# A change to a kernel

A Trainium2 kernel in Tile. Each change is traced through the code before it is run; then its result is given, and at the end why.

## The inputs

From the reference program:

~~~python
kernel_name = 'mk_decoder_preln_d2_seqx_r8_4de48b'
~~~

The reference program's inputs, by name, type and shape:

~~~text
x: float32 [64, 64, 256]
ctx_512: float32 [64, 64, 64]
L0_attn_norm_scale: float32 [256]
L0_attn_in_proj_w: float32 [256, 1284]
L0_attn_conv_weight: float32 [4, 512]
L0_attn_conv_bias: float32 [512]
L0_attn_A_log: float32 [4]
L0_attn_dt_bias: float32 [4]
L0_attn_D: float32 [512]
L0_attn_out_proj_w: float32 [512, 256]
L0_xattn_Wq: float32 [2048, 256]
L0_xattn_w_kc_q: float32 [16, 128, 192]
L0_xattn_w_kc_kv: float32 [16, 128, 64]
L0_xattn_W_qr: float32 [16, 192, 64]
L0_xattn_W_kr: float32 [16, 64, 64]
L0_xattn_Wo: float32 [256, 2048]
L0_ffn_Wr: float32 [256, 7]
L0_ffn_br: float32 [7]
L0_ffn_gate_bias: float32 [7]
L0_ffn_Wup: float32 [7, 256, 256]
L0_ffn_bup: float32 [7, 256]
L0_ffn_Wgate: float32 [7, 256, 256]
L0_ffn_bgate: float32 [7, 256]
L0_ffn_Wdown: float32 [7, 256, 256]
L0_ffn_bdown: float32 [7, 256]
L0_ffn_Wsu: float32 [256, 256]
L0_ffn_bsu: float32 [256]
L0_ffn_Wsg: float32 [256, 256]
L0_ffn_bsg: float32 [256]
L0_ffn_Wsd: float32 [256, 256]
L0_ffn_bsd: float32 [256]
L1_attn_time_decay: float32 [256]
L1_attn_time_first: float32 [256]
L1_attn_time_mix_key: float32 [1, 1, 256]
L1_attn_time_mix_value: float32 [1, 1, 256]
L1_attn_time_mix_receptance: float32 [1, 1, 256]
L1_attn_Wk: float32 [256, 256]
L1_attn_Wv: float32 [256, 256]
L1_attn_Wr: float32 [256, 256]
L1_attn_Wo: float32 [256, 256]
L1_ffn_gate_w: float32 [64, 256]
L1_ffn_mask_up_w: float32 [8, 256, 8]
L1_ffn_gate_proj_w: float32 [8, 176, 256]
L1_ffn_up_proj_w: float32 [8, 176, 256]
L1_ffn_down_proj_w: float32 [8, 256, 176]
L1_ffn_inv_map: int32 [8, 8]
~~~

## The kernel

This version passes the check below. Parts that the changes do not touch are left out, as marked.

~~~python
import concourse.bass as bass
import concourse.tile as tile
from concourse import mybir
F32 = mybir.dt.float32
I32 = mybir.dt.int32
AF = mybir.ActivationFunctionType
ALU = mybir.AluOpType
AX = mybir.AxisListType
PSUM = bass.MemoryType.PSUM
P = 128
D = 256
TB = 512
NT = TB // P
S = 64
NB = TB // S
HB = NB // 2
HT = TB // 2
# ... lines 18 to 20 left out
NBLK = 8
# ... lines 22 to 26 left out
ET = 256
SLOTS = NBLK * TB
ET_PER_E = NBLK * TB // ET
# ... lines 30 to 33 left out
def bc(ap, axis, n):
    ap = ap.unsqueeze(axis)
    shape = list(ap.shape)
    shape[axis] = n
    return ap.to_broadcast(shape)
class Engine:
    def __init__(self, plan, name, engine):
        self.plan, self.name, self.real = plan, name, engine
# ... lines 42 to 49 left out
class Plan:
    ROOM, SOON, LAST = "room", "soon", 1000
# ... lines 52 to 58 left out
        self.use, self.rings, self.marks = {}, {}, {}
        self.banks, self.bank_of, self.first_at = [], {}, {}
        self.table, self.now, self.end, self.end_dma = None, 0.0, 0.0, 0.0
# ... lines 62 to 92 left out
    def enter(self, engine, op, a, kw):
# ... lines 94 to 126 left out
        end = start + t + (170 if engine == "tensor" else 0)
        if "dma" in op:
            n = min(self.columns(x) * int(x.shape[0]) for x in aps)
            self.moved = max(self.moved, end) + 4 * n / 260
            end = self.moved + 2000
        self.use[name] = [r for r in self.use[name] if not (lo <= r[0] and r[1] <= hi)] + [[lo, hi, end, end, engine]]
# ... lines 133 to 141 left out
    def mark(self, *key):
        self.marks[key] = max(self.end, self.end_dma, self.now)
    def take(self):
        return self.banks.pop(0)[1]
    def give(self, *tiles):
        for t in tiles:
            self.banks.append((max(max(u[2], u[3]) for u in self.use[t.name]), self.bank_of.pop(t.name)))
        self.banks.sort()
    def spawn(self, stream, at=0.0, rank=None, n=0):
        self.count += 1
        self.queue.append((max(at, self.start), self.rank if rank is None else rank, self.count, stream, n))
# ... lines 153 to 157 left out
    def begin(self, item):
        at, rank, count, stream, n = item
        if n:
            at = max(at, self.banks[n - 1][0])
        return max(at, self.free.get(self.first_at.get(self.place(stream)), 0.0)), rank, count
    def play(self, streams, fillers=()):
        self.queue, self.held, self.count, self.start = [], [], 0, min(self.free.values())
# ... lines 165 to 170 left out
        while self.held or any(id(x[3]) not in waiting for x in self.queue):
            ready = [x for x in self.queue if x[4] <= len(self.banks)]
            if not ready:
                raise RuntimeError(f"streams wait for {[(h[1], h[4]) for h in self.held][:8]}")
# ... lines 175 to 195 left out
class Net:
    def __init__(self, tc, io):
        self.tc, self.io = tc, io
        self.nc = self.plan = Plan(tc.nc)
        self.give = self.plan.give
        self.wpools = {}
    def pool(self, name, side, bufs=1):
        return self.tc.alloc_tile_pool(name=name, bufs=bufs, side=side, reuse_waits="tile")
    def load(self, out, in_):
        self.nc.sync.dma_start(out, in_)
    def setup(self):
        nc, io = self.nc, self.io
        self.cp = self.tc.alloc_tile_pool(name="const", bufs=1, side="left")
# ... lines 209 to 211 left out
        self.ident = self.cp.tile([P, P], F32, name="ident")
# ... lines 213 to 224 left out
    def mm(self, shape, name):
        i = self.plan.take()
        t = self.pp.tile(shape, F32, tag=f"bank{i}", bufs=1, name=name)
        self.plan.bank_of[t.name] = i
        return t
    def open_psum(self, n):
        self.plan.banks = [(0.0, i) for i in range(n)]
        self.pp = self.tc.alloc_tile_pool(name="psum", bufs=1, space=PSUM, reuse_waits="tile")
# ... lines 233 to 246 left out
    def neg_mean_times(self, wk, mv, rs, tag="ln_nm"):
# ... lines 248 to 256 left out
        ps = self.mm([P, 2, HT], name)
# ... lines 258 to 261 left out
    def add_to_x(self, n, ps):
        self.nc.vector.tensor_add(self.x[:, n], self.x[:, n], ps)
    def w_ssm(self, side):
        nc, io = self.nc, self.io
        wp = self.pool("w_ssm", side)
# ... lines 267 to 269 left out
        vec = wp.tile([P, 26], F32, name="ssm_vec")
# ... lines 271 to 294 left out
        def t(n):
            return wk.tile(list(raw.shape), F32, tag="sp_" + n, bufs=1, name="sp_" + n)
# ... lines 297 to 311 left out
    def ssm_front(self, wk, w, n, f):
        nc, te, v, gp = self.nc, self.nc.tensor, self.nc.vector, self.nc.gpsimd
        mark, spawn = self.plan.mark, self.plan.spawn
        n0 = 2 * n
# ... lines 316 to 333 left out
        ps = self.turned(h, "sf_hT_ps")
# ... lines 335 to 337 left out
        hT = wk.tile([P, 2, HT], F32, tag="sf_hT", bufs=1, name="sf_hT")
# ... lines 339 to 368 left out
        def gate(q):
            yield [1]
            pg = proj(q * P, (q + 1) * P)
# ... lines 372 to 398 left out
            bct = f["bc"] = wk.tile([P, 2, HT], F32, tag="sf_bc", bufs=2, name="sf_bc")
# ... lines 400 to 410 left out
    def after(*marks):
        return [m for m in marks if isinstance(m, int) or m[1] >= 0]
    def ssm_tile(self, wk, w, n, t, f):
        nc, te, v, gp = self.nc, self.nc.tensor, self.nc.vector, self.nc.gpsimd
        tok = slice(t * P, (t + 1) * P)
# ... lines 416 to 448 left out
        py = self.mm([P, 4, P], "py")
# ... lines 450 to 467 left out
        wp = self.pool("w_xattn", side)
# ... lines 469 to 482 left out
        nc, te, io = self.nc, self.nc.tensor, self.io
# ... lines 484 to 502 left out
        py = self.mm([96, 2, 4, S], "xp_py")
# ... lines 504 to 532 left out
    def xattn_front(self, wk, w, n, f):
        nc, te, v, gp = self.nc, self.nc.tensor, self.nc.vector, self.nc.gpsimd
        mark = self.plan.mark
# ... lines 536 to 555 left out
        ps = self.mm([P, HB, P], "kvT_ps")
# ... lines 557 to 566 left out
        ps = self.turned(h, "xn_hT_ps")
        yield
        hT = wk.tile([P, 2, HT], F32, tag="xn_hT", bufs=1, name="xn_hT")
# ... lines 570 to 588 left out
    def xattn_tile(self, wk, w, n, t, f):
        nc, te, v, gp = self.nc, self.nc.tensor, self.nc.vector, self.nc.gpsimd
        yield self.after(("q", n, 0), ("q", n, 1), ("att", n - 1, t))
        p = wk.tile([P, 16, S], F32, tag="p", bufs=2, name="p")
        mx = wk.tile([P, 16], F32, tag="mx", bufs=2, name="mx")
        for g in range(2):
            yield [1]
            hs = slice(8 * g, 8 * g + 8)
            sc = self.mm([P, 8, S], "sc")
# ... lines 598 to 643 left out
    def w_moe(self, side):
        wp = self.pool("w_moe", side)
        nc, io = self.nc, self.io
# ... lines 647 to 652 left out
        w["before"] = wp.tile([P, P], F32, name="moe_before")
# ... lines 654 to 664 left out
        w["at"] = wp.tile([P, NBLK, 2, NT], F32, name="moe_at")
# ... lines 666 to 682 left out
    def moe_front(self, wk, w, b):
        nc, te, v, gp = self.nc, self.nc.tensor, self.nc.vector, self.nc.gpsimd
        def t(n, s, bufs=1):
            return wk.tile(s, F32, tag="mr_" + n, bufs=bufs, name="mr_" + n)
# ... lines 687 to 694 left out
        hT = wk.tile([P, 2, TB], F32, tag="mr_hT", bufs=1, name="mr_hT")
        for c in range(2):
            yield [1]
            ps = self.mm([P, TB], "hT_ps")
            for i in range(NT):
                te.transpose(ps[:, i * P:(i + 1) * P], ha[0][:, i, c * P:(c + 1) * P], self.ident)
            yield
            (v.tensor_copy if c else nc.scalar.copy)(hT[:, c], ps)
            self.give(ps)
        yield
        self.load(self.hTd[b], hT)
        self.plan.mark("rows", b)
        nc.scalar.copy(ha[1][:, :, 0:D], ha[0][:, :, 0:D])
        yield [1]
        pl = self.mm([P, NT, 7], "pl")
        for i in range(NT):
            for c in range(2):
                te.matmul(pl[:, i], hT[:, c, i * P:(i + 1) * P], w["r"][:, c], start=c == 0, stop=c == 1)
        yield
        gate, bg, eq, s1 = t("gate", [P, NT, 7]), t("bg", [P, NT, 7]), t("eq", [P, NT, 7]), t("s1", [P, NT])
        oh = w["oh"][:, b]
        v.tensor_add(gate, pl, bc(w["br"], 1, NT))
        self.give(pl)
        v.tensor_add(bg, gate, bc(w["gb"], 1, NT))
        for k in range(2):
            v.tensor_reduce(s1, bg, AX.X, ALU.max)
            v.tensor_tensor(eq, bg, bc(s1, 2, 7), ALU.is_equal)
            v.tensor_mul(eq, eq, bc(w["rank"], 1, NT))
            v.tensor_reduce(s1, eq, AX.X, ALU.max)
            v.tensor_tensor(oh[:, k], eq, bc(s1, 2, 7), ALU.is_equal)
            if k == 0:
                v.scalar_tensor_tensor(bg, oh[:, 0], -3e38, bg, ALU.mult, ALU.add)
        yield
        both, run = t("both", [P, NT, 7]), w["run"][b % 2]
        v.tensor_add(both, oh[:, 0], oh[:, 1])
        v.tensor_copy(run[:, 0], w["total"])
        for i in range(NT):
            v.tensor_add(run[:, i + 1], run[:, i], both[:, i])
        w["total"] = run[:, NT]
        yield
        sel, g2, mx, s2 = t("sel", [P, 2, NT, 7]), t("g2", [P, 2, NT]), t("mx", [P, NT]), t("s2", [P, NT])
        v.tensor_mul(sel, oh, bc(gate, 1, 2))
        v.tensor_reduce(g2, sel, AX.X, ALU.add)
        v.tensor_tensor(mx, g2[:, 0], g2[:, 1], ALU.max)
        v.tensor_sub(g2, g2, bc(mx, 1, 2))
# ... lines 740 to 744 left out
        te.matmul(rk, w["before"], both, start=True, stop=False)
        te.matmul(rk, w["ones"], run[:, 0:NT], start=False, stop=True)
        yield
        slot = t("slot", [P, NT, 7])
        v.tensor_add(slot, rk, bc(w["slot"], 1, NT))
        self.give(rk)
        v.tensor_mul(sel, oh, bc(slot, 1, 2))
        at = w["at"][:, b]
        v.tensor_reduce(at, sel, AX.X, ALU.add)
        v.tensor_copy(w["slots"][:, b], at)
        v.tensor_add(s2, g2[:, 0], g2[:, 1])
        v.reciprocal(s2, s2)
        for k in range(2):
            v.tensor_mul(ha[k][:, :, D:D + 1].rearrange("p n o -> p (n o)"), g2[:, k], s2)
# ... lines 759 to 765 stand in the diff
        yield [("x", NBLK - 1)]
        for k in range(i * 8 * P, ROWS, 16 * P):
            self.load(w["hs"][k:k + 8 * P].rearrange("(p i) d -> p i d", i=8), bc(w["zero"], 1, 8))
            yield
        self.plan.mark("zeros", i)
    def moe_row(self, w, at, row):
        self.nc.gpsimd.memset(w["gap"], 0.0)
        s = self.nc.gpsimd.indirect_dma_start(w["hs"], bass.IndirectOffsetOnAxis(at, 0), row, None).ins
        self.tc.declare_no_dep(s, group="moe_rows", reason="slots differ")
        self.tc.add_to_no_dep_group("moe_rows", s)
        w["scatters"].append(s)
    def moe_tables(self, wk, w):
        nc, v = self.nc, self.nc.vector
        def t(n, s):
            return wk.tile(s, F32, tag="mt_" + n, bufs=1, name="mt_" + n)
        cnt = self.mm([P, 7], "cnt")
        nc.tensor.matmul(cnt, w["ones"], w["total"], start=True, stop=True)
        gt, n, end = t("gt", [P, 7, ET_PER_E]), t("n", [P, 7]), t("end", [P, 7])
        v.tensor_tensor(gt, bc(cnt, 2, ET_PER_E), bc(w["thr"], 1, 7), ALU.is_gt)
        self.give(cnt)
        v.tensor_reduce(n, gt, AX.X, ALU.add)
        v.tensor_tensor_scan(end, w["ones"][:, 0:7], n, 0.0, ALU.mult, ALU.add)
        past, st, tab = t("past", [1, MAXT, 7]), t("st", [1, MAXT]), t("tab", [1, 2, MAXT])
        v.tensor_tensor(past, bc(end[0:1], 1, MAXT), bc(w["num"], 2, 7), ALU.is_le)
        v.tensor_reduce(tab[:, 0], past, AX.X, ALU.add)
        v.tensor_mul(past, past, bc(n[0:1], 1, MAXT))
        v.tensor_reduce(st, past, AX.X, ALU.add)
        v.tensor_sub(st, w["num"], st)
        v.tensor_scalar(st, st, float(ET), None, ALU.mult)
        v.scalar_tensor_tensor(tab[:, 1], tab[:, 0], float(SLOTS), st, ALU.mult, ALU.add)
        w["tab"] = wk.tile([1, 2, MAXT], I32, tag="mt_int", bufs=1, name="mt_int")
        v.tensor_copy(w["tab"], tab)
        off, of, left = t("off", [P, 7]), t("of", [P, NBLK * 2 * NT, 7]), t("left", [P, NBLK * 2 * NT])
        v.tensor_sub(off, end, n)
        v.scalar_tensor_tensor(off, off, float(ET), w["slot"], ALU.mult, ALU.subtract)
        v.tensor_mul(of, w["oh"].rearrange("p b k t e -> p (b k t) e"), bc(off, 1, NBLK * 2 * NT))
        v.tensor_reduce(left, of, AX.X, ALU.add)
        v.tensor_add(left, left, w["at"].rearrange("p b k t -> p (b k t)"))
        v.tensor_copy(self.left.rearrange("p b k t -> p (b k t)"), left)
    def moe_mat(self, m, k):
        return m[:, k * 2 * D:(k + 1) * 2 * D].rearrange("p (c n) -> p c n", c=2)
    def moe_tile(self, wk, w, j):
        nc, te, v = self.nc, self.nc.tensor, self.nc.vector
        yield self.after(("tables", 0), ("tile", j - 6))
# ... lines 810 to 817 left out
        b = wk.tile([P, D], F32, tag="bias", bufs=6, name="bias")
        nc.sync.dma_start(m, self.io["moe_pack"][bass.ds(e, 1)].rearrange("o p n -> p (o n)"))
        nc.sync.dma_start(b, w["bias"][bass.ds(e, 1)].rearrange("o n -> (o n)").partition_broadcast(P))
        yield self.after(("made", j - 3), 1)
        ps = self.mm([P, 2, ET], "ht_ps")
        for c in range(2):
            for i in range(2):
                te.transpose(ps[:, c, i * P:(i + 1) * P], h[:, i, c * P:(c + 1) * P], self.ident)
        yield
        self.plan.mark("begun", j)
        hT = wk.tile([P, 2, ET], F32, tag="htT", bufs=3, name="htT")
        v.tensor_copy(hT, ps)
        self.give(ps)
        yield [1]
        ps = yield from self.expert(wk, m, hT, 3, False)
        y = wk.tile([P, 2, D], F32, tag="y", bufs=3, name="y")
        v.tensor_add(y, ps, bc(b, 1, 2))
        self.give(ps)
        yield
        for i in range(2):
            nc.scalar.activation(y[:, i], y[:, i], AF.Copy, scale=h[:, i, D:D + 1])
        self.plan.mark("made", j)
        yield
        nc.gpsimd.dma_start(self.ys[j * ET:(j + 1) * ET].rearrange("(i p) d -> p i d", p=P), y)
        self.plan.mark("tile", j)
# ... lines 843 to 854 stand in the diff
        for i in range(2):
            nc.scalar.activation(uT[:, i], pu[:, i], AF.Identity, bias=vec[:, i:i + 1])
        self.give(pu)
        yield room
# ... lines 859 to 865 stand in the diff
            nc.scalar.activation(gT[:, i], pg[:, i], AF.Silu, bias=vec[:, 2 + i:3 + i])
        self.give(pg)
        yield
        nc.vector.tensor_mul(gT, gT, uT)
        yield room
# ... lines 871 to 877 stand in the diff
        if m is not None:
            yield [Plan.ROOM]
            if ("begun", 0) in self.plan.marks:
                return
            self.shared_left.remove(n)
        yield self.after(("rows", n // 2), ("shared", n - 2))
        b = wk.tile([P, 2, 2, HT], F32, tag="hT", bufs=2, name="sh_hT")
# ... lines 885 to 891 stand in the diff
    def moe_phase(self, wk, w):
        self.ys = self.tc.dram_tile([MAXT * ET, D], F32, name="moe_ys")
        pack = wk.tile([P, PACK], F32, tag="shared", bufs=1, name="moe_shared")
        self.load(pack, self.io["moe_pack"][7])
        def tables():
            yield self.after(("route", NBLK - 1), 1)
            self.moe_tables(wk, w)
            self.plan.mark("tables", 0)
        self.shared_left = list(range(NH))
        with self.tc.manual_schedule():
# ... lines 902 to 913 stand in the diff
    def w_wkv(self, side):
        nc, io = self.nc, self.io
        wp = self.pool("w_wkv", side)
        w = dict(pool=wp)
        for n in "kvro":
            w[n] = wp.tile([P, 2, D], F32, name="wkv_" + n)
            self.load(w[n], io["L1_attn_W" + n].rearrange("(c p) n -> p c n", p=P))
        vec = wp.tile([P, 10], F32, name="wkv_vec")
        self.load(vec, io["wkv_vec"])
        w["td"], w["tf"], w["m"] = vec[:, 0:2], vec[:, 2:4], vec[:, 4:10].rearrange("p (j c) -> p j c", j=3)
        nc.scalar.activation(w["td"], w["td"], AF.Exp)
        nc.vector.tensor_scalar(w["td"], w["td"], -1.0, None, ALU.mult)
# ... lines 926 to 931 left out
    def wkv_padded(self, wk, n, fill, bufs=1):
# ... lines 933 to 935 left out
    def wkv_plain(self, wk, n, bufs=1):
        t = wk.tile([P, 2, HB * S], F32, tag="wk_" + n, bufs=bufs, name="wk_" + n)
        return t, t.rearrange("p c (b s) -> p (c b) s", s=S)
    def wkv_front(self, wk, w, n, f):
        nc, te, v, gp = self.nc, self.nc.tensor, self.nc.vector, self.nc.gpsimd
        n0 = 2 * n
        yield self.after(("collect", n), ("scan", n - 2), ("mixed", n - 1), ("ffn", n0 - WKV_LEAD))
        self.plan.mark("wkv", n)
        yield from self.norm(wk, n0, 2, "wn", f)
        rs, nm = f["rs"], f["nm"]
        h = self.normed(wk, n0, 2, rs, nm, "wk_h")
        yield [1]
        ps = self.turned(h, "wk_hT")
# ... lines 949 to 951 left out
        nc.scalar.copy(cur, ps.rearrange("p c (b s) -> p (c b) s", s=S))
        self.give(ps)
        yield
        _, d = self.wkv_plain(wk, "d")
        gp.tensor_sub(d, cur, prv)
        yield
        def mixed(j):
            t, tv = self.wkv_plain(wk, "mix", 2)
            for c in range(2):
                q = slice(c * HB, (c + 1) * HB)
                v.scalar_tensor_tensor(tv[:, q], d[:, q], w["m"][:, j, c:c + 1], prv[:, q], ALU.mult, ALU.add)
# ... lines 963 to 977 left out
        nc.scalar.copy(kp[:, :, 1:], seq(pk))
# ... lines 979 to 982 left out
        _, vs = self.wkv_plain(wk, "v", 2)
# ... lines 984 to 992 left out
    def wkv_scan(self, wk, w, n, f):
        nc, te, v, gp = self.nc, self.nc.tensor, self.nc.vector, self.nc.gpsimd
        n0 = 2 * n
        yield self.after(("mixed", n), ("scan", n - 1))
        NQ = 2 * HB
# ... lines 998 to 1001 left out
        mx = wk.tile([P, NQ, S + 1], F32, tag="wk_mx", bufs=1, name="wk_mx")
# ... lines 1003 to 1006 left out
        _, e1 = self.wkv_plain(wk, "e1")
        _, e2 = self.wkv_plain(wk, "e2")
# ... lines 1009 to 1032 left out
        dn = den[:, :, :S]
# ... lines 1034 to 1045 left out
        o, ov = self.wkv_plain(wk, "o")
# ... lines 1047 to 1057 left out
        nc, io = self.nc, self.io
        wp = self.pool("w_gqa", side)
# ... lines 1060 to 1076 left out
        nc, te, v, gp = self.nc, self.nc.tensor, self.nc.vector, self.nc.gpsimd
# ... lines 1078 to 1098 left out
    def gqa_turned(self, wk, qa, tag):
        yield [1]
        pq = self.mm([P, 4, P], "pq")
        for g in range(4):
            self.nc.tensor.transpose(pq[:, g], qa[:, g].rearrange("p k c -> p (k c)"), self.ident)
        yield
        qT = wk.tile([P, 4, P], F32, tag=tag, bufs=2, name=tag)
        self.nc.scalar.copy(qT, pq)
# ... lines 1107 to 1109 left out
    def gqa_tile(self, wk, w, n, f):
        nc, te, v, gp = self.nc, self.nc.tensor, self.nc.vector, self.nc.gpsimd
        t = n % NT
        yield self.after(("keys", n // NT), ("scan", n // 2), ("gqa", n - 2), ("ffn", n - GQA_LEAD))
        r_ = {}
        yield from self.norm(wk, n, 1, "gn", r_)
# ... lines 1116 to 1118 left out
        for g in range(4):
            gp.tensor_scalar(qa[:, g, :, 0:16].rearrange("p k (j d) -> p k j d", j=2), xg[:, g], r_["rs"], r_["nm"], ALU.mult, ALU.add)
        qT = yield from self.gqa_turned(wk, qa, "qT")
        sc = [self.mm([P, 4, 2, S], "sc") for _ in range(4)]
        for g in range(4):
            for k in range(4):
                r = slice(32 * k, 32 * k + 32)
                for j in range(2):
                    te.matmul(sc[k][j * S:(j + 1) * S, g], qT[r, g, j * S:(j + 1) * S], f["kb"][r, 2 * t + j], start=True, stop=True)
        yield
        for k in range(4):
            v.tensor_reduce(qa[:, :, k, 16:18], sc[k], AX.X, ALU.max, negate=True)
        self.give(*sc)
        qT = yield from self.gqa_turned(wk, qa, "qT2")
        ps = [self.mm([P, 2, 4, S], "st") for _ in range(4)]
        for j in range(2):
            for k in range(4):
                r = slice(32 * k, 32 * k + 32)
# ... lines 1137 to 1154 left out
        for g in range(4):
            te.transpose(po[:, g].rearrange("p k d -> p (k d)"), oT[:, g], self.ident)
        yield
        rc = wk.tile([P, 4, 8], F32, tag="rc", bufs=2, name="rc")
        v.reciprocal(rc, po[:, :, :, 8])
        at = wk.tile([P, D], F32, tag="at", bufs=2, name="at")
        v.tensor_mul(at.rearrange("p (k g d) -> p g k d", k=8, g=4), po[:, :, :, 0:8], bc(rc, 3, 8))
        self.give(po)
        yield
        gp.tensor_add(self.x[:, n], self.x[:, n], at)
        self.plan.mark("gqa", n)
    def w_ffn(self, side):
        nc, io = self.nc, self.io
# ... lines 1168 to 1187 stand in the diff
        v.tensor_scalar(w["at"], w["at"], row, None, ALU.is_equal)
        return w
    def load_ffn(self, w):
# ... lines 1191 to 1214 stand in the diff
        nc, te, v, gp = self.nc, self.nc.tensor, self.nc.vector, self.nc.gpsimd
        def t(n, s, bufs=1, tag=None):
            return wk.tile(s, F32, tag="fr_" + (tag or n), bufs=bufs, name="fr_" + n)
        group, f["n0"] = i, n0
        yield self.after(("gqa", n0 + nt - 1), ("gqa", n0 + nt - 2), ("routed", i - 1), ("ffn", self.before(i)), ("masks", 0)) + [("shared", n) for n in self.shared_left]
        yield from self.norm(wk, n0, nt, "fn", f)
        rs, nm = f["rs"], f["nm"]
        h = wk.tile([P, nt, D], F32, tag="fr_h", bufs=1, name="fr_h")
        for i in range(nt):
            gp.tensor_scalar(h[:, i], self.x[:, n0 + i], rs[:, i:i + 1], nm[:, i:i + 1], ALU.mult, ALU.add)
        yield
        hT = f["hT"] = wk.tile([P, 2, nt * P], F32, tag="hT", bufs=2, name="hT")
        for c in range(2):
            yield [1]
            ps = self.mm([P, nt * P], "hT_ps")
            for i in range(nt):
                te.transpose(ps[:, i * P:(i + 1) * P], h[:, i, c * P:(c + 1) * P], self.ident)
            yield
            (v.tensor_copy if c else nc.scalar.copy)(hT[:, c], ps)
            self.give(ps)
        yield [1]
        pl = self.mm([P, nt, S], "pl")
        for i in range(nt):
            for c in range(2):
                te.matmul(pl[:, i], hT[:, c, i * P:(i + 1) * P], w["r"][:, c], start=c == 0, stop=c == 1)
        yield
        s1, sc = t("s1", [P, nt]), t("sc", [P, nt, S], tag="A")
        v.tensor_reduce(s1, pl, AX.X, ALU.max)
        v.tensor_sub(sc, pl, bc(s1, 2, S))
        self.give(pl)
        yield
        nc.scalar.activation(sc, sc, AF.Exp)
        yield
        v.tensor_reduce(s1, sc, AX.X, ALU.add)
        v.reciprocal(s1, s1)
        v.tensor_mul(sc, sc, bc(s1, 2, S))
        yield
        m8, rest = t("m8", [P, nt, 8]), t("rest", [P, nt, S], tag="B")
        for i in range(nt):
            v.max(m8[:, i], sc[:, i])
            v.match_replace(rest[:, i], m8[:, i], sc[:, i], 0.0)
        v.tensor_sub(sc, sc, rest)
        yield [1]
        pt = self.mm([S, nt * P], "weT_ps")
        for i in range(nt):
            te.transpose(pt[:, i * P:(i + 1) * P], sc[:, i], self.ident)
        yield
        weT = t("weT", [S, nt * P])
        nc.scalar.copy(weT, pt)
        self.give(pt)
        yield [1]
        pf = self.mm([P, nt, S], "pf")
        for i in range(nt):
            te.matmul(pf[:, i], weT[:, i * P:(i + 1) * P], w["at"], start=True, stop=True)
        yield
# ... lines 1270 to 1277 stand in the diff
        v.tensor_reduce(mx, fl, AX.X, ALU.max)
        v.tensor_sub(fl, fl, bc(mx, 2, 8))
        yield
        nc.scalar.activation(fl, fl, AF.Exp)
# ... lines 1282 to 1353 stand in the diff
            for i in range(2):
                self.moe_collect(n // 2, k, 2 * (n % 2) + i)
                yield [Plan.SOON]
        self.plan.mark("collect", n)
    GROUPS = [(0, 2), (2, 2)] + [(n, NT) for n in range(NT, NBLK * NT, NT)]
    def before(self, i):
        return sum(self.GROUPS[i - 2]) - 1 if i > 1 else -1
    def layer1(self, wk, w_wkv, w_gqa, w_ffn):
        streams = [(0, x) for x in self.moe_rest(wk)] + [(1, x) for x in [self.load_ffn(w_ffn), self.prep_ffn(wk, w_ffn)]]
        fs = [{} for _ in range(NH + NBLK)]
        streams += [(n, self.collect(n)) for n in range(NH)]
        for n in range(NH):
            streams += [(n, self.wkv_front(wk, w_wkv, n, fs[n])), (n, self.wkv_scan(wk, w_wkv, n, fs[n]))]
        for b in range(NBLK):
            g = fs[NH + b]
            streams.append((2 * b, self.gqa_front(wk, w_gqa, b, g)))
            streams += [(2 * b + t // 2, self.gqa_tile(wk, w_gqa, NT * b + t, g)) for t in range(NT)]
# ... lines 1371 to 1377 stand in the diff
        streams = [(0, self.load_rest_of_x())] + [(0, self.prep_xattn(wk, w_xattn, g)) for g in range(4)]
        for n in range(NH):
            f, g = {}, {}
            streams.append((0, self.ssm_front(wk, w_ssm, n, f)))
            streams += [(0, self.ssm_tile(wk, w_ssm, n, t, f)) for t in range(2)]
            streams.append((0, self.xattn_front(wk, w_xattn, n, g)))
            streams += [(0, self.xattn_tile(wk, w_xattn, n, t, g)) for t in range(2)]
        streams += [(0, self.moe_front(wk, w_moe, b)) for b in range(NBLK - 1)] + [(0, self.moe_zeros(w_moe, i)) for i in range(2)]
        with self.tc.manual_schedule():
            self.plan.play(streams)
    def run(self):
        self.setup()
        self.ov = self.io["out"].rearrange("b s d -> (b s) d").rearrange("(n p) d -> p n d", p=P)
        w_ssm = self.w_ssm("right")
        self.plan.mark("x", 0)
# ... lines 1393 to 1395 left out
        wk = self.pool("work0", "right")
        self.layer0(wk, w_ssm, w_xattn, w_moe)
        for p in (wk, w_xattn["pool"], w_ssm["pool"], self.pp):
# ... lines 1399 to 1401 left out
        wk = self.pool("work1", "left")
        self.moe_phase(wk, w_moe)
        for p in (wk, w_moe["pool"], self.pp):
            p.release()
        w_ffn = self.w_ffn("left")
        self.open_psum(7)
        wk = self.pool("work2", "left")
        self.layer1(wk, w_wkv, w_gqa, w_ffn)
        for p in (wk, w_ffn["pool"], w_gqa["pool"], w_wkv["pool"], self.pp):
            p.release()
        self.cp.release()
def host_layout(inputs):
    import numpy as np
    a = {k: np.ascontiguousarray(np.asarray(v)) for k, v in inputs.items()}
    g = {}
    for k in ("x", "ctx_512", "L0_attn_in_proj_w", "L0_attn_dt_bias", "L0_attn_A_log", "L0_attn_out_proj_w", "L0_xattn_Wq",
              "L0_xattn_w_kc_kv", "L0_ffn_Wr", "L0_ffn_br", "L0_ffn_gate_bias", "L0_ffn_bdown", "L0_ffn_bsd",
              "L1_attn_Wk", "L1_attn_Wv", "L1_attn_Wr", "L1_attn_Wo", "L1_ffn_inv_map"):
        g[k] = a[k]
    def cols(*vs):
        return np.ascontiguousarray(np.concatenate([v.reshape(-1, P) for v in vs]).T)
    g["ssm_vec"] = cols(a["L0_attn_norm_scale"], a["L0_attn_conv_weight"], a["L0_attn_conv_bias"], a["L0_attn_D"])
    pack = [np.concatenate([a["L0_ffn_W" + n], a["L0_ffn_Ws" + n[0]][None]]).reshape(8, 2, P, D).transpose(0, 2, 1, 3).reshape(8, P, 2 * D)
            for n in ("up", "gate", "down")]
    pack += [np.concatenate([a["L0_ffn_b" + n], a["L0_ffn_bs" + n[0]][None]]).reshape(8, 2, P).transpose(0, 2, 1) for n in ("up", "gate")]
    g["moe_pack"] = np.concatenate(pack, 2)
    g["wkv_vec"] = cols(a["L1_attn_time_decay"], a["L1_attn_time_first"], a["L1_attn_time_mix_key"],
                        a["L1_attn_time_mix_value"], a["L1_attn_time_mix_receptance"])
    g["xa_kcqT"] = a["L0_xattn_w_kc_q"].transpose(2, 0, 1)
    g["xa_qrT"] = a["L0_xattn_W_qr"].transpose(2, 0, 1)
# ... lines 1432 to 1444 stand in the diff
    g["c_ident"] = np.eye(P, dtype=f32)
    g["c_U"] = (i[:, None] % S <= i[None, :S]).astype(f32)
    g["c_L"] = (same & (i[:, None] > i[None])).astype(f32)
    inv = (f32(1) / f32(10000.0) ** (np.arange(0, S, 2, dtype=f32) / f32(S))).astype(f32)
    fr = np.arange(S, dtype=f32)[:, None] * inv[None]
    sin, cos = np.repeat(np.sin(fr), 2, -1), np.repeat(np.cos(fr), 2, -1)
    sin[:, :S // 2] = -sin[:, :S // 2]
    g["c_cos"], g["c_sin"] = np.tile(cos, (2, 1)), np.tile(sin, (2, 1))
    g["c_rank"] = np.arange(7, 0, -1).astype(f32)
    g["c_slot"] = (SLOTS * np.arange(7)).astype(f32)
    g["c_thr"] = (ET * np.arange(ET_PER_E)).astype(f32)
    g["c_num"] = np.arange(MAXT).astype(f32)
# ... lines 1457 to 1462 stand in the diff
    import concourse.bacc as bacc
    from concourse.bass_utils import run_bass_kernel_spmd
    nc = bacc.Bacc("TRN2", target_bir_lowering=False, num_devices=1)
    arrays, io = {}, {}
    for name, a in host_layout(inputs).items():
        arrays[f"in_{name}_dram"] = a
        io[name] = nc.dram_tensor(f"in_{name}_dram", a.shape, mybir.dt.from_np(a.dtype), kind="ExternalInput").ap()
    io["out"] = nc.dram_tensor("out_0_dram", (64, S, D), F32, kind="ExternalOutput").ap()
    with tile.TileContext(nc) as tc:
        Net(tc, io).run()
    r = run_bass_kernel_spmd(nc, [arrays], core_ids=[0])
    return r.results[0]["out_0_dram"]
~~~

## The check

Each version is built for the chip and then run in the instruction-level simulator with its race detector on. The run must end, and the outputs must be finite and agree with the reference within bounds. A version can fail by a data race, a semaphore race, a deadlock, NaN or inf, wrong values, a read of memory that it has not written, or a refusal by the build. The simulator fills memory that was never written with NaN and refuses most reads of bytes that still belong to an earlier tile. Tile gives a tile its slot at its first write; tiles of one tag take their slots in the order in which the code first writes them, while other ready work may be reordered; a deadlock over slots is found when the kernel is built. The race detector takes semaphore waits and drains, with what follows from them, as order. Queue order serves between TensorE's matmuls and transposes, except in the row-tile case below; on another engine it does not order a compute instruction's write after an earlier compute instruction's read, whatever the distance. It also counts as data races, when nothing orders them, two engines on one PSUM bank and 32-partition quadrant, reads included; two matmuls from different row tiles of one tiling mode into one bank and quadrant; and two Pool instructions in which different Q7 cores both read or both write the same 16 partitions, the cores being counted from each operand's start partition. A wait on an engine's compute instruction covers its earlier compute instructions. Most reads of SBUF or PSUM bytes last written under another tensor's name are refused, padding included.

## Change 1, to the kernel above

~~~diff
--- before.py
+++ after.py
@@ -759,7 +759,7 @@
         yield [("zeros", 0), ("zeros", 1)]
         for k in range(2):
             for i in range(NT):
-                yield
+                yield [Plan.SOON]
                 self.moe_row(w, w["slots"][:, b, k, i:i + 1], ha[k][:, i])
         self.plan.mark("route", b)
     def moe_zeros(self, w, i):
@@ -843,12 +843,12 @@
     def expert(self, wk, m, hT, bufs, fills, mats=None, vec=None, uT=None, tag="gT"):
         nc, te = self.nc, self.nc.tensor
         room = [Plan.ROOM, 1] if fills else [1]
-        mats = mats or [self.moe_mat(m, k) for k in range(3)]
+        mats = mats or [[self.moe_mat(m, k)[:, c] for c in range(2)] for k in range(3)]
         vec = m[:, 6 * D:6 * D + 4] if vec is None else vec
         pu = self.mm([P, 2, ET], "u_ps")
         for i in range(2):
             for c in range(2):
-                te.matmul(pu[:, i], mats[0][:, c, i * P:(i + 1) * P], hT[:, c], start=c == 0, stop=c == 1)
+                te.matmul(pu[:, i], mats[0][c][:, i * P:(i + 1) * P], hT[:, c], start=c == 0, stop=c == 1)
         yield
         if uT is None:
             uT = wk.tile([P, 2, ET], F32, tag="uT", bufs=bufs, name="uT")
@@ -859,7 +859,7 @@
         pg = self.mm([P, 2, ET], "g_ps")
         for i in range(2):
             for c in range(2):
-                te.matmul(pg[:, i], mats[1][:, c, i * P:(i + 1) * P], uT[:, c], start=c == 0, stop=c == 1)
+                te.matmul(pg[:, i], mats[1][c][:, i * P:(i + 1) * P], uT[:, c], start=c == 0, stop=c == 1)
         yield
         gT = wk.tile([P, 2, ET], F32, tag=tag, bufs=bufs, name="gT")
         for i in range(2):
@@ -871,7 +871,7 @@
         ps = self.mm([P, 2, D], "d_ps")
         for i in range(2):
             for c in range(2):
-                te.matmul(ps[:, i], gT[:, c, i * P:(i + 1) * P], mats[2][:, c], start=c == 0, stop=c == 1)
+                te.matmul(ps[:, i], gT[:, c, i * P:(i + 1) * P], mats[2][c], start=c == 0, stop=c == 1)
         yield
         return ps
     def shared(self, wk, n, m, mats=None, vec=None):
@@ -885,7 +885,7 @@
         hT, uT = b[:, 0], b[:, 1]
         self.load(hT, self.hTd[n // 2][:, :, (n % 2) * HT:(n % 2 + 1) * HT])
         yield [Plan.ROOM, 1]
-        ps = yield from self.expert(wk, m, hT, 3, True, mats, vec, uT, "aT")
+        ps = yield from self.expert(wk, m, hT, 4, True, mats, vec, uT, "aT")
         self.nc.vector.tensor_add(self.x[:, 2 * n:2 * n + 2], self.x[:, 2 * n:2 * n + 2], ps)
         self.give(ps)
         self.plan.mark("shared", n)
@@ -902,12 +902,13 @@
             self.plan.play([(0, self.moe_front(wk, w, NBLK - 1)), (0, tables())] + [(0, self.moe_tile(wk, w, j)) for j in range(MAXT)],
                            [self.shared(wk, n, pack) for n in range(8)])
     def moe_rest(self, wk):
-        ug = wk.tile([P, 4 * D], F32, tag="a", bufs=2, name="sh_ug")
-        self.load(ug, self.io["moe_pack"][7][:, 0:4 * D])
-        dn = wk.tile([P, 2 * D + 4], F32, tag="a", bufs=2, name="sh_d")
-        self.load(dn, self.io["moe_pack"][7][:, 4 * D:])
-        mats = [m.rearrange("p (c n) -> p c n", c=2) for m in (ug[:, 0:2 * D], ug[:, 2 * D:4 * D], dn[:, 0:2 * D])]
-        return [self.shared(wk, n, None, mats, dn[:, 2 * D:]) for n in self.shared_left]
+        two = []
+        for i in range(2):
+            m = wk.tile([P, 3 * D + 4], F32, tag="sc", bufs=2, name=f"sh_w{i}")
+            self.load(m[:, 0:3 * D + 4 * i], self.io["moe_pack"][7][:, 3 * D * i:3 * D * (i + 1) + 4 * i])
+            two.append(m)
+        mats = [[two[i // 3][:, i % 3 * D:(i % 3 + 1) * D] for i in (2 * k, 2 * k + 1)] for k in range(3)]
+        return [self.shared(wk, n, None, mats, two[1][:, 3 * D:]) for n in self.shared_left]
     def moe_collect(self, b, k, i):
         self.nc.gpsimd.indirect_dma_start(self.x[:, b * NT + i], None, self.ys, bass.IndirectOffsetOnAxis(self.left[:, b, k, i:i + 1], 0),
                                           compute_op=ALU.add)
@@ -1168,20 +1169,18 @@
         wp = self.pool("w_ffn", side)
         w = dict(pool=wp)
         w["r"] = wp.tile([P, 2, S], F32, name="ffn_r")
-        w["gu"] = wp.tile([P, 8, 2, 352], F32, name="ffn_gu")
+        w["gu"] = wp.tile([P, 2, 2, 11, P], F32, name="ffn_gu")
         w["d"] = wp.tile([P, 11, D], F32, name="ffn_d")
-        w["mgu"] = wp.tile([P, 2, 352], F32, name="ffn_mgu")
-        w["soft"] = wp.tile([P, NT, 4, 32], F32, name="ffn_soft")
-        nc.gpsimd.memset(w["soft"], 0.0)
-        idx = wp.tile([S, 4, 2, 8], I32, name="ffn_idx")
-        for q in range(2):
-            self.load(idx[:, :, q], io["L1_ffn_inv_map"][4 * q:4 * q + 4].partition_broadcast(S))
+        w["mgu"] = wp.tile([P, 11, P], F32, name="ffn_mgu")
+        self.scd = self.tc.dram_tile([8, NBLK * TB], F32, name="ffn_scd")
+        idx = wp.tile([S, 8, 8], I32, name="ffn_idx")
+        self.load(idx, io["L1_ffn_inv_map"].partition_broadcast(S))
         w["at"] = wp.tile([S, S], F32, name="ffn_at")
         neg = wp.tile([S, S], F32, name="ffn_neg")
         row = wp.tile([S, 1], F32, name="ffn_row")
         self.load(row, io["c_row"])
         v = nc.vector
-        v.tensor_copy(w["at"], idx.rearrange("p i q s -> p (i q s)"))
+        v.tensor_copy(w["at"], idx.rearrange("p g s -> p (g s)"))
         v.tensor_scalar(neg, w["at"], 0.0, float(S), ALU.is_lt, ALU.mult)
         v.tensor_add(w["at"], w["at"], neg)
         v.tensor_scalar(w["at"], w["at"], 0.0, S - 1.0, ALU.max, ALU.min)
@@ -1191,24 +1190,29 @@
         io = self.io
         self.load(w["r"], io["ffn_rT"].rearrange("(c p) e -> p c e", p=P))
         yield
-        for g in range(8):
-            self.load(w["gu"][:, g], io["ffn_guT"][g].rearrange("(c p) n -> p c n", p=P))
-            yield
+        for c in range(2):
+            for j in range(2):
+                self.load(w["gu"][:, c, j], io["ffn_guT"][c * P:(c + 1) * P, j])
+                yield
         self.load(w["d"], io["ffn_dT"].rearrange("(c p) n -> p c n", p=P))
         self.plan.mark("loads", 0)
     def prep_ffn(self, wk, w):
         yield [("loads", 0)]
-        for q in range(2):
-            mu = wk.tile([P, 4, 2, P], F32, tag="fr_h", bufs=1, name="ffn_mu")
-            self.load(mu, self.io["ffn_mu"].rearrange("g (c p) n -> p g c n", p=P)[:, 4 * q:4 * q + 4])
-            for i in range(4):
-                yield [Plan.ROOM, 1] if i == 0 else [Plan.ROOM]
-                if i == 0:
-                    ps = self.mm([P, 352], "mgu_ps")
-                for c in range(2):
-                    self.nc.tensor.matmul(ps, mu[:, i, c], w["gu"][:, 4 * q + i, c], start=i + c == 0, stop=i + c == 4)
+        both = wk.tile([P, 4 * P], F32, tag="fr_h", bufs=1, name="ffn_mu")
+        mu, own = both[:, 0:P].rearrange("p (c n) -> p c n", c=2), both[:, P:].rearrange("p (i n) -> p i n", i=3)
+        self.load(mu, self.io["ffn_mu"].rearrange("(c p) n -> p c n", p=P))
+        self.load(own, self.io["c_own"])
+        for k0, k1 in ((0, 4), (4, 8), (8, 11)):
+            yield [Plan.ROOM, 1]
+            ps = self.mm([P, 4, P], "mgu_ps")
+            for c in range(2):
+                for j in range(2):
+                    self.nc.tensor.matmul(ps[j * S:(j + 1) * S, 0:k1 - k0], mu[:, c], w["gu"][:, c, j, k0:k1], start=c == 0, stop=c == 1)
             yield
-            self.nc.vector.tensor_copy(w["mgu"][:, q], ps)
+            for i, (a, b) in enumerate(((0, 5), (5, 10), (10, 11))):
+                a, b = max(a, k0), min(b, k1)
+                if a < b:
+                    self.nc.vector.tensor_mul(w["mgu"][:, a:b], ps[:, a - k0:b - k0], bc(own[:, i], 1, b - a))
             self.give(ps)
         self.plan.mark("masks", 0)
     def ffn_front(self, wk, w, i, n0, nt, f):
@@ -1270,8 +1274,7 @@
         fl, z = t("fl", [P, nt * 8, 8], tag="A"), t("z", [P, nt * 8, 8], tag="B")
         v.tensor_copy(fl.rearrange("p (n g) s -> p n (g s)", g=8), pf)
         self.give(pf)
-        sca, mx = t("sca", [P, nt * 8], 2), t("mx", [P, nt * 8])
-        f["sca"] = sca
+        sca, mx = t("sca", [P, nt * 8]), t("mx", [P, nt * 8])
         v.tensor_reduce(sca, fl, AX.X, ALU.add)
         v.tensor_scalar(z, fl, 0.0, -1e9, ALU.is_equal, ALU.mult)
         v.tensor_add(fl, fl, z)
@@ -1282,72 +1285,99 @@
         yield
         v.tensor_reduce(mx, fl, AX.X, ALU.add)
         v.reciprocal(mx, mx)
-        soft = w["soft"][:, 0:nt].rearrange("p n i k -> p (n i) k")
-        v.tensor_mul(soft[:, :, 0:16].rearrange("p m (q s) -> p m q s", q=2), fl.rearrange("p (m q) s -> p m q s", q=2),
-                     bc(mx.rearrange("p (m q) -> p m q", q=2), 3, 8))
-        yield
+        soft = t("soft", [P, nt, 2, 8, 8])
+        for j in range(2):
+            v.tensor_mul(soft[:, :, j], fl.rearrange("p (n g) s -> p n g s", g=8), bc(mx.rearrange("p (n g) -> p n g", g=8), 3, 8))
+        yield
+        yield [1]
+        psc = self.mm([nt * 8, P], "scaT_ps")
+        te.transpose(psc, sca, self.ident)
+        yield
+        scaT = t("scaT", [nt * 8, P])
+        nc.scalar.copy(scaT, psc)
+        self.give(psc)
+        yield
+        for i in range(nt):
+            self.load(self.scd[:, (n0 + i) * P:(n0 + i + 1) * P], scaT[8 * i:8 * i + 8])
+        self.plan.mark("weights", group)
         yield [1]
         pm = self.mm([P, nt * P], "smT_ps")
         for i in range(nt):
-            te.transpose(pm[:, i * P:(i + 1) * P], w["soft"][:, i].rearrange("p i k -> p (i k)"), self.ident)
+            te.transpose(pm[:, i * P:(i + 1) * P], soft[:, i].rearrange("p j g s -> p (j g s)"), self.ident)
         yield
         smT = f["smT"] = t("smT", [P, nt * P], 2)
         nc.scalar.copy(smT, pm)
         self.give(pm)
         self.plan.mark("routed", group)
-    def ffn_tile(self, wk, w, group, n, f):
+    SETS = [[((0, 1), (0, 0)), ((5, 6), (1, 1))], [((2, 3), (0, 0)), ((7, 8), (1, 1))], [((4, 9), (0, 1)), ((10,), (2,))]]
+    def ffn_half(self, wk, w, group, h, f):
         nc, te, v = self.nc, self.nc.tensor, self.nc.vector
-        yield self.after(("routed", group), ("ffn", n - 2))
-        t = n - f["n0"]
-        tok = slice(t * P, (t + 1) * P)
-        room = [Plan.ROOM]
-        a = wk.tile([P, 8, 176], F32, tag="a", bufs=2, name="a")
-        al = a.rearrange("p g n -> p (g n)")
-        for q in range(2):
-            pg = []
-            for j in range(4):
-                yield [Plan.ROOM, 1] + self.after(("held", n - 1))
-                ps = self.mm([P, 352], "gu_ps")
-                pg.append(ps)
-                if 4 * q + j == 7:
-                    self.plan.mark("held", n)
-                for c in range(2):
-                    te.matmul(ps, f["hT"][:, c, tok], w["gu"][:, 4 * q + j, c], start=c == 0, stop=False)
-            for j in range(4):
-                r = slice(32 * j, 32 * j + 32)
-                te.matmul(pg[j], f["smT"][r, tok], w["mgu"][r, q], start=False, stop=True)
-            yield
-            for j in range(4):
-                nc.scalar.activation(a[:, 4 * q + j], pg[j][:, 0:176], AF.Silu)
-            yield
-            for j in range(4):
-                e, k = 4 * q + j, t * 8 + 2 * j + q
-                v.scalar_tensor_tensor(a[:, e], a[:, e], f["sca"][:, k:k + 1], pg[j][:, 176:352], ALU.mult, ALU.mult)
-            self.give(*pg)
-        aT = []
-        yield self.after(("summed", n - 1))
-        for k0, k1 in ((0, 4), (4, 8), (8, 11)):
-            yield [Plan.ROOM, Plan.SOON, 1]
-            pa = self.mm([P, 4, P], "aT_ps")
-            for k in range(k0, k1):
-                te.transpose(pa[:, k - k0], al[:, k * P:(k + 1) * P], self.ident)
-            b = wk.tile([P, 4, P], F32, tag="aT", bufs=3, name="aT")
-            aT.append((k0, k1, pa, b))
-        yield
-        for k0, k1, pa, b in aT:
-            (v.tensor_copy if k0 == 4 else nc.scalar.copy)(b[:, 0:k1 - k0], pa[:, 0:k1 - k0])
-            self.give(pa)
-        yield [Plan.ROOM]
-        acc = self.pp.tile([P, D], F32, tag="acc", bufs=1, name="acc")
-        for k0, k1, _, b in aT:
-            for k in range(k0, k1):
-                te.matmul(acc, b[:, k - k0], w["d"][:, k], start=k == 0, stop=k == 10)
-        yield
-        self.add_to_x(n, acc)
-        self.plan.mark("summed", n)
-        yield
-        self.plan.mark("ffn", n)
-        self.load(self.ov[:, n], self.x[:, n])
+        yield self.after(("weights", group), ("ffn", 2 * h - 4))
+        sc = wk.tile([P, 3, HT], F32, tag="sc", bufs=2, name="ffn_sc")
+        tok = slice(h * HT, (h + 1) * HT)
+        for g in range(8):
+            self.load(sc[32 * (g % 4):32 * (g % 4) + 32, g // 4], self.scd[g, tok].partition_broadcast(32))
+        yield
+        for g in range(8):
+            self.load(sc[16 * g:16 * g + 16, 2], self.scd[g, tok].partition_broadcast(16))
+        self.plan.mark("spread", h)
+        yield self.after(("routed", group), ("queued", h - 1))
+        t = 2 * h - f["n0"]
+        tok = slice(t * P, (t + 2) * P)
+        for s in range(3):
+            sets, pg = self.SETS[s], []
+            for ks, _ in sets:
+                for j in range(2):
+                    yield [Plan.ROOM, 1]
+                    ps = self.mm([P, 2, HT], "gu_ps")
+                    pg.append(ps)
+                    for i, k in enumerate(ks):
+                        for c in range(2):
+                            te.matmul(ps[:, i], w["gu"][:, c, j, k], f["hT"][:, c, tok], start=i + c == 0, stop=False)
+            for i in range(2):
+                for q, (ks, own) in enumerate(sets):
+                    for j in range(2):
+                        if i < len(ks):
+                            r = slice(64 * j + 32 * q, 64 * j + 32 * q + 32) if s < 2 else slice(64 * j, 64 * j + 64)
+                            te.matmul(pg[2 * q + j][:, i], w["mgu"][r, ks[i]], f["smT"][r, tok], start=False, stop=i == len(ks) - 1)
+            self.plan.spawn(self.ffn_gate(wk, w, h, 3 * h + s, sets, pg, sc), self.plan.end)
+        self.plan.mark("queued", h)
+    def ffn_gate(self, wk, w, h, m, sets, pg, sc):
+        nc, v = self.nc, self.nc.vector
+        yield self.after(("gated", m - 1), ("down", m - 2))
+        aT = [wk.tile([P, 2, HT], F32, tag="aT", bufs=4, name="aT") for _ in sets]
+        for i, (ks, own) in enumerate(sets):
+            nc.scalar.activation(aT[i][:, 0:len(ks)], pg[2 * i][:, 0:len(ks)], AF.Silu)
+        self.plan.mark("gated", m)
+        yield
+        for i, (ks, own) in enumerate(sets):
+            v.tensor_mul(aT[i][:, 0:len(ks)], aT[i][:, 0:len(ks)], pg[2 * i + 1][:, 0:len(ks)])
+        self.give(*pg)
+        yield
+        for i, (ks, own) in enumerate(sets):
+            (nc.gpsimd if i else v).tensor_mul(aT[i][:, 0:len(ks)], aT[i][:, 0:len(ks)],
+                                                      sc[:, own[0]:own[-1] + 1] if own[0] < own[-1] else bc(sc[:, own[0]], 1, len(ks)))
+        yield [Plan.ROOM] + self.after(("down", m - 1), *[("summed", h - 1)] * (m % 3 == 0))
+        yield from self.ffn_down(w, h, m, sets, aT)
+    def ffn_down(self, w, h, m, sets, aT):
+        te = self.nc.tensor
+        if m % 3 == 0:
+            self.acc = self.pp.tile([P, 2, D], F32, tag="acc", bufs=1, name="acc")
+        acc = self.acc
+        for t in range(2):
+            for (ks, _), a in zip(sets, aT):
+                for i, k in enumerate(ks):
+                    te.matmul(acc[:, t], a[:, i, t * P:(t + 1) * P], w["d"][:, k], start=k + t == 0, stop=k + t == 11)
+        self.plan.mark("down", m)
+        if m % 3 < 2:
+            return
+        yield
+        self.nc.vector.tensor_add(self.x[:, 2 * h:2 * h + 2], self.x[:, 2 * h:2 * h + 2], acc)
+        self.plan.mark("summed", h)
+        yield
+        for n in (2 * h, 2 * h + 1):
+            self.plan.mark("ffn", n)
+        self.load(self.ov[:, 2 * h:2 * h + 2], self.x[:, 2 * h:2 * h + 2])
     def collect(self, n):
         yield self.after(("wkv", n - 4), ("collect", n - 1), ("shared", n))
         for k in range(2):
@@ -1371,7 +1401,7 @@
         for i, (n0, nt) in enumerate(self.GROUPS):
             f = {}
             streams.append((n0 // 2, self.ffn_front(wk, w_ffn, i, n0, nt, f)))
-            streams += [(n // 2, self.ffn_tile(wk, w_ffn, i, n, f)) for n in range(n0, n0 + nt)]
+            streams += [(h, self.ffn_half(wk, w_ffn, i, h, f)) for h in range(n0 // 2, (n0 + nt) // 2)]
         with self.tc.manual_schedule():
             self.plan.play(streams)
     def layer0(self, wk, w_ssm, w_xattn, w_moe):
@@ -1432,13 +1462,11 @@
     g["xa_krT"] = a["L0_xattn_W_kr"].transpose(2, 0, 1)
     g["xa_WoT"] = a["L0_xattn_Wo"].T
     g["ffn_rT"] = a["L1_ffn_gate_w"].T
-    g["ffn_guT"] = np.concatenate([a["L1_ffn_gate_proj_w"], a["L1_ffn_up_proj_w"]], 1).transpose(0, 2, 1)
-    g["ffn_dT"] = a["L1_ffn_down_proj_w"].transpose(0, 2, 1).reshape(8 * 176, D)
-    mu = np.zeros((8, D, P), np.float32)
-    for j in range(8):
-        at = 32 * (j % 4) + 8 * (j // 4)
-        mu[j, :, at:at + 8] = a["L1_ffn_mask_up_w"][j]
-    g["ffn_mu"] = mu
+    at = [176 * (4 * (k // 5) + p // 32) + 32 * (k % 5) + p % 32 for k in range(10) for p in range(P)]
+    at += [176 * (p // 16) + 160 + p % 16 for p in range(P)]
+    g["ffn_guT"] = np.stack([a["L1_ffn_" + n + "_proj_w"].reshape(8 * 176, D)[at].T.reshape(D, 11, P) for n in ("gate", "up")], 1)
+    g["ffn_dT"] = a["L1_ffn_down_proj_w"].transpose(0, 2, 1).reshape(8 * 176, D)[at]
+    g["ffn_mu"] = a["L1_ffn_mask_up_w"].transpose(1, 0, 2).reshape(D, S)
     i = np.arange(P)
     same = (i[:, None] // S) == (i[None] // S)
     f32 = np.float32
@@ -1457,6 +1485,8 @@
     g["c_before"] = (i[:, None] < i[None]).astype(f32)
     k = np.arange(P) % 32
     g["c_kvmask"] = np.stack([(k // 8 == j) | (k == 16 + j) for j in range(2)], 1).astype(f32)
+    r = np.arange(P)[:, None] % S // 8
+    g["c_own"] = np.stack([i[None] // 32 == r, 4 + i[None] // 32 == r, i[None] // 16 == r], 1).astype(f32)
     g["c_row"] = np.arange(S, dtype=f32)[:, None]
     return {n: np.ascontiguousarray(v) for n, v in g.items()}
 def kernel(**inputs):
~~~

### Trace

**Step 1. The hunks in order.**
- `moe_front`: a bare `yield` before each `moe_row` becomes `yield [Plan.SOON]`.
- `expert`: `mats` becomes a list of per-`c` APs.
- `shared`: tag "aT" goes from 3 to 4 slots.
- `moe_rest`: two "sc" tiles [P, 772] replace the two "a" tiles.
- `w_ffn`: new shapes for `gu` and `mgu`, DRAM tile `scd`, `idx` in plain order, `w["soft"]` and its memset gone.
- `load_ffn`, `prep_ffn`: new loads, column-tiled mask product, `c_own` mask.
- `ffn_front`: `sca` is transposed and stored in `scd`; `soft` is duplicated over `j`; new mark "weights".
- `ffn_half`, `ffn_gate`, `ffn_down` replace `ffn_tile`; `acc` is now [P, 2, D].
- `layer1` streams and `host_layout` follow.

**Step 2. Shared-expert weights.** The pack is 6·256+4 = 1540 columns. For i=0 columns 0:768 go to `m[:, 0:768]`; for i=1, 768:1540 go to 772 columns. `mats[k][c]` reads index 2k+c: k=1, c=1 gives 3, so `two[1][:, 0:256]`, which is pack column 768. k=2, c=1 gives 5, so `two[1][:, 512:768]`. `vec` is `two[1][:, 768:772]`, written. Columns 768:772 of `two[0]` are unwritten, and nothing reads them.

**Step 3. Do these tiles block the "sc" slots of the halves?** `ffn_half` writes `sc` after ("weights", group); group 0's front first waits on `[("shared", n) for n in self.shared_left]`. All readers of `sh_w0` and `sh_w1` are issued before the third "sc" write, and that write can wait on them. No cycle.

**Step 4. Host order.** For k<10, `at` gives expert 4·(k//5)+p//32, column 32·(k%5)+p%32, covering columns 0..159. The last chunk gives expert p//16, columns 160..175. That totals 1408 = 11·128 rows. `ffn_guT` is [D, 2, 11, P], and slice `[c*P:(c+1)*P, j]` is [P, 11, P], matching `gu[:, c, j]`. `ffn_dT` uses the same `at`. `ffn_mu` becomes [256, 64] with column 8g+s.

**Step 5. `prep_ffn`.** `both` is 512 columns: `mu` [P,2,64], `own` [P,3,128]; both loads fill their whole views. The output is `ps[j*S:(j+1)*S, 0:k1-k0]`, N = 4·128 = 512 fp32, one bank. Order: c=0,j=0 starts on quadrants 0-1; c=0,j=1 starts on quadrants 2-3; then the c=1 pair. Could the second start destroy the first partial? The Trainium skill's PSUM page says `first_mm` clears bits only over the bank and the quadrants written, so it cannot. Start partitions 0 and 64 are legal column tiles.
Masking for k 4..7: i=0 takes 4:5, i=1 takes 5:8. For 8..10: i=1 takes 8:10, i=2 takes 10:11. All eleven chunks are written. `c_own` rows compare with p%64//8 = g, agreeing with the row order (j, g, s).

**Step 6. Routing.** `idx` is now in g order and `fl` splits as (n g), so `sca` column 8i+g is expert g. The transpose gives [nt·8, 128], and `scaT[8*i:8*i+8]` goes to `scd[:, (n0+i)*P:...]`. `soft` is wholly written by j=0,1 for every nt. Its transpose has rows 64j+8g+s. The removed memset covered only padding columns of the old layout; none remain.

**Step 7. Are the `scd` reads ordered and covered?** Half 0 reads tokens 0:256; group 0 stored tiles 0 and 1. Half 2 reads 512:768, stored by group 2 with nt=4. "weights" is marked after the stores are issued, so tracked DRAM dependencies carry the data wait. `sc[32*(g%4)..., g//4]` for eight g fills columns 0 and 1; `sc[16*g..., 2]` fills column 2. No byte is missing. Slot reuse: two slots, and half h waits ("ffn", 2h-4), marked by half h-2 after its gates.

**Step 8. Gate and up matmuls.** `ps` [P,2,256] fp32 is 2048 B, one bank. s=0, ks=(0,1): i=0,c=0 starts; i=1,c=0 has start False. Its columns' bits were cleared by that start and not set since, so it overwrites; c=1 adds. The mask product for q=0,j=1 uses rows 64:96, for q=1,j=0 rows 32:64; each bank sees one 32-row tile for both i. s=2 uses 64-row tiles, again one per bank. Is a bank hit from two row tiles of one mode? `pg[2*q+j]` with r fixed by (j,q) closes that. The K=128 matmuls are of another mode. For k=4 the 64 rows are zeroed outside experts 0..3 by `own`.

**Step 9. `ffn_gate`.** ACT reads `pg[0]` and `pg[2]`; VectorE reads `pg[1]` and `pg[3]`, one PSUM input each. Pool multiplies SBUF only. Factors: own (0,0) broadcasts `sc[:, 0]` to [P,2,256]; (0,1) takes `sc[:, 0:2]`; (2,) takes one copy of `sc[:, 2]`. Partition p of chunk 0 is expert p//32, equal to the broadcast. For ks=(10,) only half of aT is written, and only i=0 is read. "aT": two tiles a gate, four slots, ("down", m-2) awaited.

**Step 10. `ffn_down`.** start is true only at k=0,t=0; t=1,k=0 lands on columns 256:512 with clear bits and overwrites. The last is k=10,t=1. `t=0` gets chunks 0,1,5,6 / 2,3,7,8 / 4,9,10: eleven in all. `acc` has one slot; m%3==0 waits ("summed", h-1). `self.acc` is replaced only after the previous half's "down" marks, because ("down", m-1) chains them.

**Step 11. Banks.** Seven plus `acc` is eight. A half may hold three and want a fourth while a gate holds four; the gate releases after its VectorE multiply and needs no bank, and ("queued", h-1) keeps two halves from both collecting. How the other streams hold banks at 1137-1154 is left out; the old tile also held up to three while asking for one.

**Step 12. Space.** In the last phase: "a" −11264 B, "sc" +6208, "aT" +2048, `mgu` +2816, `scaT` +512, `sca` −128, `soft` even: +192 B. The expert phase gains 2048 B. The totals cannot be formed from the printed lines.

**Step 13. `Plan.SOON` in `moe_front`.** Its handling is left out, but `collect` already yields it around indirect DMAs. It touches no buffer.

**Step 14. Weighing.** No step reached a failure. The riskiest new access is the half-bank accumulation without its own start, in `gu_ps` and `acc`; `start=i+c==0` and `start=k+t==0`, each issued first in its bank, close it. What remains is the unseen bank planning and the space totals. The forecast is that the version will pass.

Verdict before the run: it passes the check (chance of passing: 82 in 100).

### Result

The version passed the check. It also gave the right result on a Trainium2 chip.

## Why change 1 passed

A near version failed with a data race:

~~~text
PsumBankConflict: PSUM bank conflict (core 0): PE WRITE(gu_ps_11384) and the earlier PE WRITE(gu_ps_11384) both use PSUM bank 3, partitions 0-31, and nothing orders them: the earlier instruction is PE instruction #3978 and engine PE is only synchronized with PE instructions through #3962. PSUM collision: two Tensor Engine matmuls from different row tiles (stationary operands at SBUF partitions 32 and 0, tiling mode 32x128) write the same PSUM bank quadrant (partitions 0-127 and 0-127) without ordering. The PE array runs different row tiles of one tiling mode concurrently; on trn2 this is NRT error 1004 (PSUM_COLLISION) at 4 or more fp32 columns per matmul and silently wrong sums at 1-2 colum [cut]
~~~

From that version to this one (the hunks that bear on the fault; 2 others are left out):

~~~diff
--- before.py
+++ after.py
@@ -1310,5 +1310,5 @@
         self.give(pm)
         self.plan.mark("routed", group)
-    SETS = [(0, 5), (1, 6), (2, 7), (3, 8), (4, 9), (10,)]
+    SETS = [[((0, 1), (0, 0)), ((5, 6), (1, 1))], [((2, 3), (0, 0)), ((7, 8), (1, 1))], [((4, 9), (0, 1)), ((10,), (2,))]]
     def ffn_half(self, wk, w, group, h, f):
         nc, te, v = self.nc, self.nc.tensor, self.nc.vector
@@ -1326,6 +1326,6 @@
         tok = slice(t * P, (t + 2) * P)
         for s in range(3):
-            sets, pg = self.SETS[2 * s:2 * s + 2], []
-            for ks in sets:
+            sets, pg = self.SETS[s], []
+            for ks, _ in sets:
                 for j in range(2):
                     yield [Plan.ROOM, 1]
@@ -1336,10 +1336,9 @@
                             te.matmul(ps[:, i], w["gu"][:, c, j, k], f["hT"][:, c, tok], start=i + c == 0, stop=False)
             for i in range(2):
-                for j in range(2):
-                    for q in range(2):
-                        ks = sets[i ^ q]
-                        if len(ks) > q:
-                            r = slice(64 * j + 32 * q, 64 * j + 32 * q + 32) if len(ks) == 2 else slice(64 * j, 64 * j + 64)
-                            te.matmul(pg[2 * (i ^ q) + j][:, q], w["mgu"][r, ks[q]], f["smT"][r, tok], start=False, stop=True)
+                for q, (ks, own) in enumerate(sets):
+                    for j in range(2):
+                        if i < len(ks):
+                            r = slice(64 * j + 32 * q, 64 * j + 32 * q + 32) if s < 2 else slice(64 * j, 64 * j + 64)
+                            te.matmul(pg[2 * q + j][:, i], w["mgu"][r, ks[i]], f["smT"][r, tok], start=False, stop=i == len(ks) - 1)
             self.plan.spawn(self.ffn_gate(wk, w, h, 3 * h + s, sets, pg, sc), self.plan.end)
         self.plan.mark("queued", h)
~~~

The place that could most easily have broken is the mask product in `ffn_half`, which adds 32-row matmuls (64-row ones for s=2) into the `gu_ps` banks.

In the near version `SETS` began `(0, 5), (1, 6)`, so a bank held one chunk of experts 0-3 and one of experts 4-7. Their nonzero `mgu` rows differ by 32. The write went to `pg[2 * (i ^ q) + j][:, q]` with `r = slice(64 * j + 32 * q, ...)`. For j=0 one bank therefore received stationary rows 0 and 32, in mode 32x128, on partitions 0-127. The message names exactly this: positions "32 and 0", both writes to `gu_ps_11384` in bank 3.

For s<2 this version puts chunks of the same experts into one bank, `(0, 1)` in one and `(5, 6)` in another, and it writes `pg[2 * q + j][:, i]`. Both j and q fix the bank as well as `r`, so `i` changes only the column half. For s=2 the row slice is `slice(64 * j, 64 * j + 64)` and again depends on j alone.

The deciding rule is that two row tiles of one tiling mode may not write one bank and quadrant unordered. The message states it, and the Trainium skill's PSUM page agrees, reporting error 1004 at four or more fp32 columns. Queue order does not help there.

The trace in hindsight. The forecast was right. Step 8 decided it: it asked whether one bank is hit from two row tiles of one mode and closed that with the bank `pg[2*q+j]` and `r` both fixed by (j,q), the very property the near version lacked. Step 6 misstates one detail: the removed memset zeroed the whole of `w["soft"]`, not only its padding columns. Its conclusion holds, because only the padding still depended on those zeros. Step 14 called the half-bank accumulation the riskiest access, while the near run broke at the row tiles. Step 11 rested partly on left-out bank planning, step 12 could not form the totals, and step 13 rested on unseen handling of `Plan.SOON`. The pass settles that the kernel fits, that bank planning does not deadlock and that the new pacing builds.

To carry over. When small-K matmuls are regrouped into shared PSUM banks, list for each bank and quadrant the stationary start partition of every writer, and check that writers of one tiling mode that nothing orders all use the same row tile.
